# A change to a kernel

A Trainium2 kernel in Tile for eight cores. Each change is traced through the code before it is run; then its result is given, and at the end why.

## The inputs

From the reference program:

~~~python
kernel_name = 'mk_adaln_d1_jaxref_r4_884b7f'
~~~

The reference program's inputs, by name, type and shape, before any split over the cores:

~~~text
L0_attn_x: bfloat16 [2, 1024, 512]
L0_attn_Wq: bfloat16 [512, 2048]
L0_attn_Wk: bfloat16 [512, 512]
L0_attn_Wv: bfloat16 [512, 512]
L0_attn_Wo: bfloat16 [2048, 512]
L0_ffn_w_gate_up: bfloat16 [4096, 512]
L0_ffn_w_proj: bfloat16 [512, 2048]
L0_c: bfloat16 [2, 512]
L0_wmod: bfloat16 [512, 3072]
~~~

## The kernel

This version passes the check below.

~~~python
import ml_dtypes
import numpy as np
import concourse.bass as bass
import concourse.tile as tile
from concourse import mybir
BF = mybir.dt.bfloat16
F32 = mybir.dt.float32
AF = mybir.ActivationFunctionType
ALU = mybir.AluOpType
AX = mybir.AxisListType
EIGHT = ("core_a", "core_b", "hbm")
GROUPS = [list(range(8))]
S = 1024
def input_shard_spec():
    return {
        "L0_attn_x": (None, EIGHT, None),
        "L0_attn_Wq": (None, EIGHT),
        "L0_attn_Wk": (None, EIGHT),
        "L0_attn_Wv": (None, EIGHT),
        "L0_ffn_w_gate_up": (EIGHT, None),
        "L0_ffn_w_proj": (None, EIGHT),
        "L0_wmod": (None, EIGHT),
    }
def _tables():
    half = 32
    inv = 1.0 / 10000.0 ** (np.arange(half, dtype=np.float32) / half)
    ang = np.arange(S, dtype=np.float32)[:, None] * inv[None, :].astype(np.float32)
    cos = np.cos(ang).T
    sin = np.sin(ang).T
    c = np.tile(cos, (4, 1))
    s = np.concatenate([-sin, sin, -sin, sin], axis=0)
    ident = np.eye(128, dtype=np.float32)
    perm = ident[:, np.arange(128) ^ 32]
    cst = np.concatenate([ident, perm], axis=1)
    rope = np.concatenate([c, s], axis=1)
    return cst.astype(ml_dtypes.bfloat16), rope.astype(ml_dtypes.bfloat16)
class Steps:
    def __init__(self):
        self.now = 0
        self.due = []
    def later(self, delay, fn):
        self.due.append((self.now + delay, fn))
    def tick(self):
        self.now += 1
        run = [f for t, f in self.due if t <= self.now]
        self.due = [(t, f) for t, f in self.due if t > self.now]
        for f in run:
            f()
    def drain(self):
        while self.due:
            self.tick()
def kernel(tc, ins, outs):
    nc = tc.nc
    x, wq, wk, wv, wo = (ins["L0_attn_" + n] for n in ("x", "Wq", "Wk", "Wv", "Wo"))
    wgu, wpr, cin, wmod = (ins[n] for n in ("L0_ffn_w_gate_up", "L0_ffn_w_proj", "L0_c", "L0_wmod"))
    out = outs[0]
    cst_np, rope_np = _tables()
    cst_d = nc.inline_tensor(cst_np, name="cst_tab")
    rope_d = nc.inline_tensor(rope_np, name="rope_tab")
    V, A, G, T = nc.vector, nc.scalar, nc.gpsimd, nc.tensor
    SYNC = mybir.DependencyInfo(mybir.DependencyClass.Sync, mybir.DependencyReason.DATA)
    st = Steps()
    later = st.later
    with (
        tc.sbuf_pool(name="const", bufs=1) as cp,
        tc.sbuf_pool(name="work", bufs=2) as wp,
        tc.sbuf_pool(name="pw", bufs=3) as pw,
        tc.psum_pool(name="ps_s", bufs=2) as ps_s,
        tc.psum_pool(name="ps_o", bufs=2) as ps_o,
        tc.psum_pool(name="ps_g", bufs=2) as ps_g,
    ):
        def gbank(dt=F32, shape=(128, 512)):
            return ps_g.tile(list(shape), dt, name="g", tag="g")
        def ctile(shape, dt, name):
            return cp.tile(shape, dt, name=name)
        xs = [ctile([128, 512], BF, f"xs{b}") for b in range(2)]
        cst = ctile([128, 256], BF, "cst")
        c8 = ctile([8, 128], BF, "c8")
        wqkv = ctile([128, 4, 448], BF, "wqkv")
        rope = ctile([128, 2, S], BF, "rope")
        wo_sb = ctile([128, 16, 512], BF, "wo_sb")
        zmine = [ctile([128, 512], BF, f"zm{b}") for b in range(2)]
        zall = [ctile([128, 8, 512], BF, f"za{b}") for b in range(2)]
        mmine = ctile([128, 12], BF, "mmine")
        mall = ctile([128, 8, 12], BF, "mall")
        wg_a = ctile([128, 8, 4, 512], BF, "wg_a")
        wp_a = ctile([128, 8, 2, 512], BF, "wp_a")
        ot = [ctile([128, 8, 256], BF, f"ot{b}") for b in range(2)]
        at = [ctile([128, 8, 256], BF, f"at{b}") for b in range(2)]
        ones = ctile([128, 128], BF, "ones")
        neghalf = ctile([128, 1], F32, "neghalf")
        qT = [ctile([128, 2, S], BF, f"qT{b}") for b in range(2)]
        kz = [ctile([128, 2, S], BF, f"kz{b}") for b in range(2)]
        v1 = [ctile([128, 8, 65], BF, f"v1{b}") for b in range(2)]
        mod = ctile([128, 24, 2], F32, "mod")
        gbc = ctile([128, 2, 2, 512], BF, "gbc")
        wb = [ctile([128, 4, 448], BF, f"wb{b}") for b in range(2)]
        ident, perm = cst[:, 0:128], cst[:, 128:256]
        early_cm = tc.sbuf_pool(name="early", bufs=1)
        ep = early_cm.__enter__()
        wm = ep.tile([128, 4, 384], BF, name="wm")
        wg_in = ep.tile([128, 4, 512], BF, name="wg_in")
        wp_in = ep.tile([128, 4, 256], BF, name="wp_in")
        wg_m = ep.tile([128, 4, 512], BF, name="wg_m")
        wp_m = ep.tile([128, 2, 512], BF, name="wp_m")
        shared = [t[:] for t in (*zall, mall, wg_a, wp_a, *at)]
        with (
            tc.manual_schedule(),
            tc.collective(replica_groups=GROUPS, shared_outs=shared, sems=11) as cc,
        ):
            sem = iter(cc.sems)
            def exchange(dst, src, **pat):
                s_ = next(sem)
                inc = cc.remote_dma_broadcast_einops(dst, src, remote_sem=s_, **pat)
                return cc.wait_inc(s_, inc, acquire=[dst])
            nc.sync.dma_start(out=xs[0][:], in_=x[0])
            nc.scalar.dma_start(out=c8[:], in_=cin[:, :].rearrange("b (k p) -> (b k) p", p=128))
            nc.scalar.dma_start(out=cst[:, 0:128], in_=cst_d[:, 0:128])
            nc.sync.dma_start(out=wm[:], in_=wmod[:, :].rearrange("(k p) n -> p k n", p=128))
            nc.scalar.dma_start(out=wg_in[:], in_=wgu[:, :].rearrange("(t p) d -> p t d", p=128))
            nc.sync.dma_start(out=xs[1][:], in_=x[1])
            nc.sync.dma_start(out=wqkv[:, :, 0:256], in_=wq[:, :].rearrange("(k p) n -> p k n", p=128))
            nc.scalar.dma_start(out=wqkv[:, :, 256:320], in_=wk[:, :].rearrange("(k p) n -> p k n", p=128))
            nc.scalar.dma_start(out=wqkv[:, :, 384:448], in_=wv[:, :].rearrange("(k p) n -> p k n", p=128))
            zero = ctile([128, 512], BF, "zero")
            V.memset(zero[:], 0.0)
            for b in range(2):
                V.memset(kz[b][64:128, 0, :], 0.0)
                V.memset(kz[b][0:64, 1, :], 0.0)
            G.memset(neghalf[:], -0.5)
            G.memset(ones[:], 1.0)
            for b in range(2):
                G.memset(v1[b][:, :, 64:65], 1.0)
            def warm(n):
                w_ = ps_o.tile([128, 512], F32, name="warm", tag="o")
                for _ in range(n):
                    T.matmul(w_[:], lhsT=zero[:, 0:128], rhs=zero[:], start=True, stop=True)
            def rstd(var_ap, mul, eps, name):
                ve = wp.tile([128, 1], F32, name="ve_" + name, tag="ve")
                V.tensor_scalar(out=ve[:], in0=var_ap, scalar1=mul, scalar2=eps, op0=ALU.mult, op1=ALU.add)
                rs = wp.tile([128, 1], F32, name="rs_" + name, tag="rs")
                G.tensor_tensor(out=rs[:], in0=ve[:], in1=neghalf[:], op=ALU.pow)
                return rs
            def ln_stats(src, name):
                s6 = wp.tile([128, 6], F32, name="st_" + name, tag="st")
                V.bn_stats(out=s6[:], in_=src)
                mv = wp.tile([128, 2], F32, name="mv_" + name, tag="mv")
                V.bn_aggr(out=mv[:], in_=s6[:])
                return mv, rstd(mv[:, 1:2], 1.0, 1e-5, name)
            def ln_apply(src, dst, mv, rs):
                return V.tensor_scalar(out=dst, in0=src, scalar1=mv[:, 0:1], scalar2=rs[:], op0=ALU.subtract, op1=ALU.mult)
            def transpose4(src_chunks):
                pt = gbank(BF, (128, 4, 128))
                for i, s_ in enumerate(src_chunks):
                    T.transpose(pt[:, i, :], s_, ident)
                return pt
            v3 = lambda a: a.rearrange("p (g e) -> p g e", e=64)
            def quant(src, n, name):
                ng = n // 64
                sc = wp.tile([128, 4 * ng], F32, name="sc" + name, tag="sc")
                scb = ctile([128, 4 * ng], BF, "scb" + name)
                th = ctile([128, 4 * ng], F32, "th" + name)
                dst = ep.tile([128, 4, n], BF, name="q" + name)
                def scales():
                    V.tensor_reduce(out=sc[:], in_=src[:].rearrange("p t (g e) -> p (t g) e", e=64),
                                    axis=AX.X, op=ALU.add, apply_absolute_value=True)
                    V.tensor_scalar(out=scb[:], in0=sc[:], scalar1=1.0 / 64.0, scalar2=1e-8, op0=ALU.mult, op1=ALU.max)
                    V.tensor_scalar(out=th[:], in0=scb[:], scalar1=0.501953125, scalar2=None, op0=ALU.mult)
                def tern(t):
                    bc = lambda a: a[:, t * ng:(t + 1) * ng].unsqueeze(2).broadcast_to([128, ng, 64])
                    ab = ep.tile([128, n], BF, name="ab" + name, tag="ab", bufs=4)
                    A.activation(ab[:], src[:, t, :], AF.Abs)
                    sg = ep.tile([128, n], BF, name="sg" + name, tag="sg", bufs=4)
                    A.activation(sg[:], src[:, t, :], AF.Sign)
                    G.tensor_tensor(out=v3(sg[:]), in0=v3(sg[:]), in1=bc(scb[:]), op=ALU.mult)
                    G.tensor_tensor(out=v3(ab[:]), in0=v3(ab[:]), in1=bc(th[:]), op=ALU.subtract)
                    later(1, lambda: V.scalar_tensor_tensor(out=dst[:, t, :], in0=ab[:], scalar=0.0, in1=sg[:], op0=ALU.is_gt, op1=ALU.mult))
                return scales, tern, dst
            g_scales, g_tern, qg = quant(wg_in, 512, "g")
            p_scales, p_tern, qp = quant(wp_in, 256, "p")
            def flip(q_, c, dst):
                pt = transpose4([q_[:, t, c * 128:(c + 1) * 128] for t in range(4)])
                later(1, lambda: A.copy(dst[:, c, :], pt[:].rearrange("p a b -> p (a b)")))
            zt = [wp.tile([128, 512], BF, name=f"z{b}", tag="z") for b in range(2)]
            warm(8)
            m0 = ln_stats(xs[0][:], "a0")
            ln_apply(xs[0][:], zt[0][:], *m0)
            cps = ps_o.tile([128, 8], BF, name="cps", tag="o")
            T.transpose(cps[:], c8[:], ident[0:8, 0:8])
            pt = transpose4([zt[0][:, i * 128:(i + 1) * 128] for i in range(4)])
            ct = ctile([128, 8], BF, "ct")
            V.tensor_copy(ct[:], cps[:])
            cth = ctile([128, 8], F32, "cth")
            A.activation(cth[:], ct[:], AF.Tanh, scale=0.5)
            V.tensor_copy(zmine[0][:], pt[:].rearrange("p a b -> p (a b)"))
            exchange(zall[0][:], zmine[0][:], repeat="R p f -> S p R f")
            cs1 = ctile([128, 8], F32, "cs1")
            V.scalar_tensor_tensor(out=cs1[:], in0=cth[:], scalar=1.0, in1=ct[:], op0=ALU.add, op1=ALU.mult)
            csil = ctile([128, 2, 4], BF, "csil")
            V.tensor_scalar(out=csil[:].rearrange("p b k -> p (b k)"), in0=cs1[:], scalar1=0.5, scalar2=None, op0=ALU.mult)
            mps = ps_o.tile([128, 3, 2], F32, name="mps", tag="o")
            for i in range(3):
                for k in range(4):
                    T.matmul(mps[:, i, :], lhsT=wm[:, k, i * 128:(i + 1) * 128], rhs=csil[:, :, k], start=(k == 0), stop=(k == 3))
            mflat = mps[:].rearrange("p a b -> p (a b)")
            V.tensor_copy(mmine[:, 0:6], mflat)
            m_done = V.tensor_tensor(out=mmine[:, 6:12], in0=mflat, in1=mmine[:, 0:6], op=ALU.subtract)
            exchange(mall[:], mmine[:], repeat="R p f -> S p R f")
            m1 = ln_stats(xs[1][:], "a1")
            g_scales()
            V.tensor_copy(wqkv[:, :, 320:384], wqkv[:, :, 256:320])
            warm(8)
            def after(dma, inst):
                tc.add_manual_dep(dma.ins, inst.ins.name, SYNC, reason="keep the DMA engines free for the exchange")
            after(nc.sync.dma_start(out=cst[:, 128:256], in_=cst_d[:, 128:256]), m_done)
            after(nc.sync.dma_start(out=rope[:], in_=rope_d[:, :].rearrange("p (t s) -> p t s", t=2)), m_done)
            after(nc.sync.dma_start(out=wp_in[:], in_=wpr[:, :].rearrange("(t p) h -> p t h", p=128)), m_done)
            def z1_part():
                ln_apply(xs[1][:], zt[1][:], *m1)
                pt1 = transpose4([zt[1][:, i * 128:(i + 1) * 128] for i in range(4)])
                A.copy(zmine[1][:], pt1[:].rearrange("p a b -> p (a b)"))
                exchange(zall[1][:], zmine[1][:], repeat="R p f -> S p R f")
            for t in range(3):
                g_tern(t)
            V.tensor_tensor(out=mod[:].rearrange("p (r i) b -> p r (i b)", i=3), in0=mall[:, :, 0:6], in1=mall[:, :, 6:12], op=ALU.add)
            sab = ctile([128, 4, 2], BF, "sab")
            V.tensor_copy(sab[:], mod[:, 0:4, :])
            cap = ctile([128, 4, 2], F32, "cap")
            V.tensor_scalar(out=cap[:], in0=mod[:, 4:8, :], scalar1=1.0, scalar2=None, op0=ALU.add)
            def scale_w(b):
                for k in range(4):
                    if k % 2:
                        A.activation(wb[b][:, k, :], wqkv[:, k, :], AF.Copy, scale=cap[:, k, b:b + 1])
                    else:
                        V.tensor_scalar(out=wb[b][:, k, :], in0=wqkv[:, k, :], scalar1=cap[:, k, b:b + 1], scalar2=None, op0=ALU.mult)
            scale_w(0)
            bps = ps_o.tile([128, 3, 2], F32, name="bps", tag="o")
            for m in range(3):
                for k in range(4):
                    T.matmul(bps[:, m, :], lhsT=wqkv[:, k, m * 128:(m + 1) * 128], rhs=sab[:, k, :], start=(k == 0), stop=(k == 3))
            qb = ctile([128, 3, 2], F32, "qb")
            V.tensor_copy(qb[:], bps[:])
            bvp = ps_o.tile([1, 2, 64], F32, name="bvp", tag="o")
            for b in range(2):
                for k in range(4):
                    T.matmul(bvp[:, b, :], lhsT=sab[:, k, b:b + 1], rhs=wqkv[:, k, 384:448], start=(k == 0), stop=(k == 3))
            bv = ctile([1, 2, 64], BF, "bv")
            V.tensor_copy(bv[:], bvp[:])
            cbp = ctile([128, 4, 2], F32, "cbp")
            gate = ctile([128, 2, 4, 2], F32, "gate")
            def gates():
                V.tensor_scalar(out=cbp[:], in0=mod[:, 16:20, :], scalar1=1.0, scalar2=None, op0=ALU.add)
                for gi, base in ((0, 8), (1, 20)):
                    src = mod[:, base:base + 4, :]
                    gs = wp.tile([128, 4, 2], F32, name=f"gs{gi}", tag="gs")
                    V.tensor_scalar(out=gs[:], in0=src, scalar1=0.0, scalar2=2.0, op0=ALU.is_ge, op1=ALU.mult)
                    ng_ = wp.tile([128, 4, 2], F32, name=f"gn{gi}", tag="gn")
                    V.tensor_scalar(out=ng_[:], in0=src, scalar1=-1.0, scalar2=None, op0=ALU.mult)
                    ga_ = wp.tile([128, 4, 2], F32, name=f"gab{gi}", tag="gab")
                    V.tensor_tensor(out=ga_[:], in0=ng_[:], in1=src, op=ALU.max)
                    V.tensor_scalar(out=ga_[:], in0=ga_[:], scalar1=0.25, scalar2=0.5 if gi else 1.0, op0=ALU.max, op1=ALU.mult)
                    V.scalar_tensor_tensor(out=gate[:, gi, :, :], in0=gs[:], scalar=-1.0, in1=ga_[:], op0=ALU.add, op1=ALU.mult)
            def gate_rows(b, gi):
                dg = wp.tile([128, 4, 128], BF, name="dg", tag="dg")
                for k in range(4):
                    V.tensor_scalar(out=dg[:, k, :], in0=ident, scalar1=gate[:, gi, k, b:b + 1], scalar2=None, op0=ALU.mult)
                def mm():
                    gp = gbank()
                    T.matmul(gp[:], lhsT=ones[:], rhs=dg[:].rearrange("p a b -> p (a b)"), start=True, stop=True)
                    later(1, lambda: A.copy(gbc[:, b, gi, :], gp[:]))
                later(1, mm)
            def qkv_atoms(b, half, on_act):
                za = zall[b]
                r0 = half * 4
                ts = slice(half * 512, half * 512 + 512)
                def qk(m):
                    pp = gbank()
                    for k in range(4):
                        T.matmul(pp[:], lhsT=wb[b][:, k, m * 128:(m + 1) * 128], rhs=za[:, r0:r0 + 4, k * 128:(k + 1) * 128],
                                 start=(k == 0), stop=(k == 3))
                    qs = wp.tile([128, 512], BF, name="qs", tag="qs")
                    t1 = wp.tile([128, 512], BF, name="t1", tag="t1")
                    t2 = wp.tile([128, 512], BF, name="t2", tag="t2")
                    def evac():
                        if on_act:
                            A.activation(qs[:], pp[:], AF.Identity, bias=qb[:, m, b:b + 1])
                        else:
                            V.tensor_scalar(out=qs[:], in0=pp[:], scalar1=qb[:, m, b:b + 1], scalar2=None, op0=ALU.add)
                        later(1, rot)
                    def rot():
                        pr = gbank()
                        T.matmul(pr[:], lhsT=perm, rhs=qs[:], start=True, stop=True)
                        G.tensor_tensor(out=t1[:], in0=qs[:], in1=rope[:, 0, ts], op=ALU.mult)
                        V.tensor_tensor(out=t2[:], in0=pr[:], in1=rope[:, 1, ts], op=ALU.mult)
                        if m < 2:
                            V.tensor_tensor(out=qT[b][:, m, ts], in0=t1[:], in1=t2[:], op=ALU.add)
                        else:
                            for hf in range(2):
                                ps = slice(64 * hf, 64 * hf + 64)
                                V.tensor_tensor(out=kz[b][ps, hf, ts], in0=t1[ps, :], in1=t2[ps, :], op=ALU.add)
                    later(1, evac)
                def vv():
                    vp = gbank(F32, (128, 4, 64))
                    for j in range(4):
                        for k in range(4):
                            T.matmul(vp[:, j, :], lhsT=za[:, r0 + j, k * 128:(k + 1) * 128], rhs=wb[b][:, k, 384:448], start=(k == 0), stop=False)
                        T.matmul(vp[:, j, :], lhsT=ones[0:1, :], rhs=bv[:, b, :], start=False, stop=True)
                    later(1, lambda: V.tensor_copy(v1[b][:, r0:r0 + 4, 0:64], vp[:]))
                nop = lambda: None
                return [lambda: qk(2), nop, lambda: qk(0), nop, lambda: qk(1), nop, vv]
            t12 = ctile([128, 2, 512], BF, "t12")
            t22 = ctile([128, 2, 512], BF, "t22")
            def qkv_all(b):
                za = zall[b]
                def proj(m):
                    pp = ps_s.tile([128, 2, 512], F32, name="pp", tag="s")
                    for k in range(4):
                        for hf in range(2):
                            T.matmul(pp[:, hf, :], lhsT=wb[b][:, k, m * 128:(m + 1) * 128],
                                     rhs=za[:, 4 * hf:4 * hf + 4, k * 128:(k + 1) * 128], start=(k == 0), stop=(k == 3))
                    qs = wp.tile([128, 2, 512], BF, name="qs2", tag="qs2")
                    A.activation(qs[:], pp[:], AF.Identity, bias=qb[:, m, b:b + 1])
                    return qs
                def rot(m, qs):
                    t1 = t12
                    V.tensor_tensor(out=t1[:], in0=qs[:], in1=rope[:, 0, :].rearrange("p (a s) -> p a s", a=2), op=ALU.mult)
                    t2 = t22
                    for hf in range(2):
                        pr = gbank()
                        T.matmul(pr[:], lhsT=perm, rhs=qs[:, hf, :], start=True, stop=True)
                        V.tensor_tensor(out=t2[:, hf, :], in0=pr[:], in1=rope[:, 1, hf * 512:hf * 512 + 512], op=ALU.mult)
                    fl = lambda a: a.rearrange("p a s -> p (a s)")
                    if m < 2:
                        V.tensor_tensor(out=qT[b][:, m, :], in0=fl(t1[:]), in1=fl(t2[:]), op=ALU.add)
                    else:
                        for hf in range(2):
                            ps = slice(64 * hf, 64 * hf + 64)
                            V.tensor_tensor(out=kz[b][ps, hf, :], in0=fl(t1[ps]), in1=fl(t2[ps]), op=ALU.add)
                def vv(half):
                    vp = ps_o.tile([128, 4, 64], F32, name="vp", tag="o")
                    for j in range(4):
                        for k in range(4):
                            T.matmul(vp[:, j, :], lhsT=za[:, half * 4 + j, k * 128:(k + 1) * 128], rhs=wb[b][:, k, 384:448], start=(k == 0), stop=False)
                        T.matmul(vp[:, j, :], lhsT=ones[0:1, :], rhs=bv[:, b, :], start=False, stop=True)
                    A.copy(v1[b][:, half * 4:half * 4 + 4, 0:64], vp[:])
                s2 = proj(2)
                g_tern(3)
                s0 = proj(0)
                rot(2, s2)
                s1 = proj(1)
                rot(0, s0)
                st.drain()
                vv(0)
                z1_part()
                vv(1)
                rot(1, s1)
                for c in range(4):
                    flip(qg, c, wg_m)
                    st.tick()
            fst = [{} for _ in range(2)]
            def wo_atoms(b):
                F = fst[b]
                def mm(j0):
                    if j0 == 0:
                        F["wop"] = gbank()
                    for j in range(j0, j0 + 4):
                        T.matmul(F["wop"][:], lhsT=at[b][:, j // 2, (j % 2) * 128:(j % 2) * 128 + 128], rhs=wo_sb[:, j, :],
                                 start=(j == 0), stop=(j == 15))
                    if j0 == 12:
                        later(1, ln2)
                def ln2():
                    x1 = F["x1"] = lp.tile([128, 512], F32, name=f"x1{b}")
                    V.tensor_tensor(out=x1[:], in0=F["wop"][:], in1=gbc[:, b, 0, :], op=ALU.mult)
                    V.tensor_tensor(out=x1[:], in0=x1[:], in1=xs[b][:], op=ALU.add)
                    mv, rs = ln_stats(x1[:], f"f{b}")
                    def fin():
                        z2 = wp.tile([128, 512], BF, name="z2", tag="z")
                        ln_apply(x1[:], z2[:], mv, rs)
                        later(1, lambda: tr(z2))
                    later(1, fin)
                def tr(z2):
                    pt = transpose4([z2[:, i * 128:(i + 1) * 128] for i in range(4)])
                    h2 = F["h2"] = lp.tile([128, 4, 128], BF, name=f"h2{b}")
                    def ev():
                        for k in range(4):
                            V.tensor_scalar(out=h2[:, k, :], in0=pt[:, k, :], scalar1=cbp[:, k, b:b + 1],
                                            scalar2=mod[:, 12 + k, b:b + 1], op0=ALU.mult, op1=ALU.add)
                    later(1, ev)
                return [lambda j=j: mm(j) for j in (0, 4, 8, 12)]
            def gu_atoms(b, wide, sq_eng):
                F = fst[b]
                def half(pg, hc, i0):
                    for i in (i0, i0 + 1):
                        r, o_ = (hc + i) // 4, ((hc + i) % 4) * 128
                        for k in range(4):
                            T.matmul(pg[:, i, :], lhsT=wg_a[:, r, k, o_:o_ + 128], rhs=F["h2"][:, k, :], start=(k == 0), stop=(k == 3))
                def gate_done():
                    pg = F["pg"]
                    th = wp.tile([128, 4, 128], BF, name="th", tag="th")
                    u = F["u"] = wp.tile([128, 4, 128], BF, name="u", tag="u")
                    def a1():
                        A.activation(th[:], pg, AF.Tanh, scale=0.5)
                        later(1, lambda: V.scalar_tensor_tensor(out=u[:], in0=th[:], scalar=1.0, in1=pg, op0=ALU.add, op1=ALU.mult))
                    later(0 if wide else 1, a1)
                def up_done(j):
                    pu, u = F["pu"], F["u"]
                    if j == 0:
                        F["hh"] = lp.tile([128, 16, 128], BF, name=f"hh{b}", tag="hh")
                        F["sq"] = lp.tile([128, 16, 128], BF, name=f"sq{b}", tag="sq")
                    hh, sq = F["hh"], F["sq"]
                    js = slice(4 * j, 4 * j + 4)
                    def a1():
                        V.tensor_tensor(out=hh[:, js, :], in0=u[:], in1=pu, op=ALU.mult)
                        if sq_eng is A:
                            A.activation(sq[:, js, :], hh[:, js, :], AF.Square)
                        else:
                            G.tensor_tensor(out=sq[:, js, :], in0=hh[:, js, :], in1=hh[:, js, :], op=ALU.mult)
                    later(1, a1)
                def atom(j, w):
                    if w == 0 and wide:
                        t_ = ps_s.tile([128, 2, 4, 128], F32, name="gu", tag="s")
                        F["pg"], F["pu"] = t_[:, 0], t_[:, 1]
                    elif not wide and w % 2 == 0:
                        F["pg" if w == 0 else "pu"] = gbank(F32, (128, 4, 128))[:]
                    if w < 2:
                        half(F["pg"], 4 * j, 2 * w)
                        if w == 1:
                            gate_done()
                    else:
                        half(F["pu"], 16 + 4 * j, 2 * (w - 2))
                        if w == 3:
                            up_done(j)
                return [lambda j=j, w=w: atom(j, w) for j in range(4) for w in range(4)]
            def proj_atoms(b):
                F = fst[b]
                def mm(c, j0):
                    cs_ = slice(256 * c, 256 * c + 256)
                    if j0 == 0:
                        F["yp", c] = gbank(F32, (128, 256))
                    for j in range(j0, j0 + 8):
                        T.matmul(F["yp", c][:], lhsT=F["hh"][:, j, :], rhs=wp_a[:, j // 2, j % 2, cs_], start=(j == 0), stop=(j == 15))
                    if j0 == 8:
                        later(1, lambda: fin(c))
                def ss():
                    sp_ = ps_o.tile([128, 1], F32, name="sp", tag="o")
                    for j in range(16):
                        T.matmul(sp_[:], lhsT=F["sq"][:, j, :], rhs=ones[:, 0:1], start=(j == 0), stop=(j == 15))
                    def r():
                        F["rr"] = rstd(sp_[:], 1.0 / 8192.0, float(np.finfo(np.float32).eps), f"r{b}")
                    later(1, r)
                def fin(c):
                    cs_ = slice(256 * c, 256 * c + 256)
                    y1 = wp.tile([128, 256], F32, name="y1", tag="y1")
                    V.scalar_tensor_tensor(out=y1[:], in0=F["yp", c][:], scalar=F["rr"][:], in1=gbc[:, b, 1, cs_], op0=ALU.mult, op1=ALU.mult)
                    y = wp.tile([128, 256], BF, name="y", tag="y")
                    V.tensor_tensor(out=y[:], in0=y1[:], in1=F["x1"][:, cs_], op=ALU.add)
                    dst = zall[b][:].rearrange("p r f -> p (r f)").rearrange("p (c r f) -> p c r f", c=2, r=8)[:, c]
                    exchange(dst, y[:], repeat="R p f -> S p R f")
                    nc.sync.dma_start(out=out[b].rearrange("(r p) f -> p r f", p=128)[:, :, cs_], in_=dst)
                return [lambda c=c, j=j: mm(c, j) for c in range(2) for j in (0, 8)], ss
            groups = []
            for b in range(2):
                for qi in range(8):
                    for g0 in range(0, qi + 1, 2):
                        groups.append((b, qi, g0, min(2, qi + 1 - g0)))
            stile, ptile, otile = {}, {}, {}
            def emit_s(i):
                b, qi, g0, n = groups[i]
                s_ = stile[i] = ps_s.tile([128, 2, 2, 2, 128], F32, name="s", tag="s")
                for kk in range(n):
                    ks = slice((g0 + kk) * 128, (g0 + kk + 1) * 128)
                    for hf in range(2):
                        T.matmul(s_[:, kk, hf, :, :], lhsT=kz[b][:, hf, ks], rhs=qT[b][:, :, qi * 128:(qi + 1) * 128], start=True, stop=True)
            def emit_exp(i):
                n = groups[i][3]
                p_ = ptile[i] = pw.tile([128, 2, 2, 2, 128], BF, name="p", tag="p")
                A.activation(p_[:, 0:n], stile.pop(i)[:, 0:n], AF.Exp, scale=0.125)
            def emit_mask(i):
                b, qi, g0, n = groups[i]
                if g0 + n == qi + 1:
                    pd = ptile[i][:, n - 1].rearrange("p a b c -> p (a b) c")
                    G.affine_select(out=pd, in_=pd, pattern=[[0, 4], [1, 128]], base=0, channel_multiplier=-1,
                                    compare_op=ALU.is_ge, fill=0.0)
            def emit_pv(i):
                b, qi, g0, n = groups[i]
                if g0 == 0:
                    otile[b, qi] = ps_o.tile([128, 4, 65], F32, name="o", tag="o")
                o, p_ = otile[b, qi], ptile.pop(i)
                for kk in range(n):
                    kb = g0 + kk
                    for h in range(4):
                        T.matmul(o[:, h, :], lhsT=p_[:, kk, h % 2, h // 2, :], rhs=v1[b][:, kb, :],
                                 start=(kb == 0 and h == 0), stop=(kb == qi), skip_group_check=True)
                if g0 + n == qi + 1:
                    later(1, lambda: normalize(b, qi))
            def normalize(b, qi):
                o = otile.pop((b, qi))
                rc = wp.tile([128, 4], F32, name="rc", tag="rc")
                V.reciprocal(out=rc[:], in_=o[:, :, 64])
                on = wp.tile([128, 4, 64], BF, name="on", tag="on")
                V.tensor_tensor(out=on[:], in0=o[:, :, 0:64], in1=rc[:].unsqueeze(2).broadcast_to([128, 4, 64]), op=ALU.mult)
                def tr():
                    op = ps_o.tile([128, 2, 128], BF, name="op", tag="o")
                    for c in range(2):
                        T.transpose(op[:, c, :], on[:, 2 * c:2 * c + 2, :].rearrange("p a b -> p (a b)"), ident)
                    def ev():
                        V.tensor_copy(ot[b][:, qi, :], op[:].rearrange("p a b -> p (a b)"))
                        if qi == 7:
                            exchange(at[b][:], ot[b][:], rearrange="R p S f -> S p R f")
                    later(1, ev)
                later(1, tr)
            def run(atoms):
                for a in atoms:
                    st.tick()
                    a()
            qkv_all(0)
            exchange(wg_a[:], wg_m[:], repeat="R p c h -> S p R c h")
            w_fill = [p_scales] + [lambda t=t: p_tern(t) for t in range(4)]
            w_flip = [lambda c=c: flip(qp, c, wp_m) for c in range(2)]
            def send_w():
                exchange(wp_a[:], wp_m[:], repeat="R p c h -> S p R c h")
                for h in range(4):
                    nc.sync.dma_start(out=wo_sb[:, 4 * h:4 * h + 4, :], in_=wo[512 * h:512 * (h + 1), :].rearrange("(j p) n -> p j n", p=128))
            g_rows = [gates] + [lambda b=b, gi=gi: gate_rows(b, gi) for b in range(2) for gi in range(2)]
            fills = {0: [], 1: []}
            nb = len(groups) // 2
            seq0 = [[] for _ in range(nb)]
            for k, a in enumerate(w_fill):
                seq0[min(nb - 1, k)].append(a)
            for k, a in enumerate(w_flip):
                seq0[7 + k].append(a)
            seq0[9].append(send_w)
            seq0[0].append(lambda: scale_w(1))
            q1 = qkv_atoms(1, 0, False) + qkv_atoms(1, 1, False)
            for k, a in enumerate(q1):
                seq0[min(nb - 1, 2 + k)].append(a)
            for k, a in enumerate(g_rows):
                seq0[min(nb - 1, 13 + k)].append(a)
            emit_s(0)
            late = None
            for i in range(nb):
                if i + 1 < nb:
                    emit_s(i + 1)
                emit_exp(i)
                st.tick()
                emit_mask(i)
                if i > 0:
                    emit_pv(i - 1)
                for a in seq0[i]:
                    a()
            emit_pv(nb - 1)
            st.drain()
            early_cm.__exit__(None, None, None)
            late_cm = tc.sbuf_pool(name="late", bufs=1, reuse_waits="tile")
            lp = late_cm.__enter__()
            gu0 = gu_atoms(0, False, G)
            f0 = wo_atoms(0) + [lambda: None] * 6 + gu0[:8]
            seq1 = [[] for _ in range(nb)]
            for k, a in enumerate(f0):
                seq1[min(nb - 1, 3 + (k * (nb - 3)) // len(f0))].append(a)
            emit_s(nb)
            for i in range(nb, 2 * nb):
                if i + 1 < 2 * nb:
                    emit_s(i + 1)
                emit_exp(i)
                st.tick()
                emit_mask(i)
                if i > nb:
                    emit_pv(i - 1)
                for a in seq1[i - nb]:
                    a()
            emit_pv(2 * nb - 1)
            run(gu0[8:])
            p0, ss0 = proj_atoms(0)
            run(wo_atoms(1))
            run(p0[:1] + [ss0] + p0[1:])
            st.drain()
            run(gu_atoms(1, True, A))
            p1, ss1 = proj_atoms(1)
            st.drain()
            run(p1[:1] + [ss1] + p1[1:])
            st.drain()
            late_cm.__exit__(None, None, None)
~~~

## The check

Each version is built for the chip and then run in the instruction-level simulator with its race detector on. The run must end, and the outputs must be finite and agree with the reference within bounds. A version can fail by a data race, a semaphore race, a deadlock, NaN or inf, wrong values, a read of memory that it has not written, or a refusal by the build. The simulator fills memory that was never written with NaN and refuses most reads of bytes that still belong to an earlier tile. Tile gives a tile its slot at its first write; tiles of one tag take their slots in the order in which the code first writes them, while other ready work may be reordered; a deadlock over slots is found when the kernel is built.

## Change 1, to the kernel above

~~~diff
--- before.py
+++ after.py
@@ -65,10 +65,11 @@
         tc.sbuf_pool(name="const", bufs=1) as cp,
         tc.sbuf_pool(name="work", bufs=2) as wp,
         tc.sbuf_pool(name="pw", bufs=3) as pw,
-        tc.psum_pool(name="ps_s", bufs=2) as ps_s,
         tc.psum_pool(name="ps_o", bufs=2) as ps_o,
         tc.psum_pool(name="ps_g", bufs=2) as ps_g,
     ):
+        s_cm = tc.psum_pool(name="ps_s", bufs=2)
+        ps_s = s_cm.__enter__()
         def gbank(dt=F32, shape=(128, 512)):
             return ps_g.tile(list(shape), dt, name="g", tag="g")
         def ctile(shape, dt, name):
@@ -89,9 +90,9 @@
         at = [ctile([128, 8, 256], BF, f"at{b}") for b in range(2)]
         ones = ctile([128, 128], BF, "ones")
         neghalf = ctile([128, 1], F32, "neghalf")
-        qT = [ctile([128, 2, S], BF, f"qT{b}") for b in range(2)]
-        kz = [ctile([128, 2, S], BF, f"kz{b}") for b in range(2)]
-        v1 = [ctile([128, 8, 65], BF, f"v1{b}") for b in range(2)]
+        qT = [[ctile([128, 2, 512], BF, f"qT{b}{h}") for h in range(2)] for b in range(2)]
+        kz = [[ctile([128, 2, 512], BF, f"kz{b}{h}") for h in range(2)] for b in range(2)]
+        v1 = [[ctile([128, 4, 65], BF, f"v1{b}{h}") for h in range(2)] for b in range(2)]
         mod = ctile([128, 24, 2], F32, "mod")
         gbc = ctile([128, 2, 2, 512], BF, "gbc")
         wb = [ctile([128, 4, 448], BF, f"wb{b}") for b in range(2)]
@@ -103,7 +104,7 @@
         wp_in = ep.tile([128, 4, 256], BF, name="wp_in")
         wg_m = ep.tile([128, 4, 512], BF, name="wg_m")
         wp_m = ep.tile([128, 2, 512], BF, name="wp_m")
-        shared = [t[:] for t in (*zall, mall, wg_a, wp_a, *at)]
+        shared = [t[:] for t in (*zall, mall, wg_a, wp_a, *at, *ot)]
         with (
             tc.manual_schedule(),
             tc.collective(replica_groups=GROUPS, shared_outs=shared, sems=11) as cc,
@@ -125,12 +126,14 @@
             zero = ctile([128, 512], BF, "zero")
             V.memset(zero[:], 0.0)
             for b in range(2):
-                V.memset(kz[b][64:128, 0, :], 0.0)
-                V.memset(kz[b][0:64, 1, :], 0.0)
+                for h in range(2):
+                    V.memset(kz[b][h][64:128, 0, :], 0.0)
+                    V.memset(kz[b][h][0:64, 1, :], 0.0)
             G.memset(neghalf[:], -0.5)
             G.memset(ones[:], 1.0)
             for b in range(2):
-                G.memset(v1[b][:, :, 64:65], 1.0)
+                for h in range(2):
+                    G.memset(v1[b][h][:, :, 64:65], 1.0)
             def warm(n):
                 w_ = ps_o.tile([128, 512], F32, name="warm", tag="o")
                 for _ in range(n):
@@ -161,23 +164,25 @@
                 scb = ctile([128, 4 * ng], BF, "scb" + name)
                 th = ctile([128, 4 * ng], F32, "th" + name)
                 dst = ep.tile([128, 4, n], BF, name="q" + name)
+                ab = [ep.tile([128, n], BF, name="ab" + name, tag="ab", bufs=4) for t in range(4)]
+                sg = [ep.tile([128, n], BF, name="sg" + name, tag="sg", bufs=4) for t in range(4)]
+                def red(t0, t1):
+                    V.tensor_reduce(out=sc[:, t0 * ng:t1 * ng], in_=src[:, t0:t1, :].rearrange("p t (g e) -> p (t g) e", e=64),
+                                    axis=AX.X, op=ALU.add, apply_absolute_value=True)
                 def scales():
-                    V.tensor_reduce(out=sc[:], in_=src[:].rearrange("p t (g e) -> p (t g) e", e=64),
-                                    axis=AX.X, op=ALU.add, apply_absolute_value=True)
                     V.tensor_scalar(out=scb[:], in0=sc[:], scalar1=1.0 / 64.0, scalar2=1e-8, op0=ALU.mult, op1=ALU.max)
                     V.tensor_scalar(out=th[:], in0=scb[:], scalar1=0.501953125, scalar2=None, op0=ALU.mult)
-                def tern(t):
+                def act(t):
+                    A.activation(ab[t][:], src[:, t, :], AF.Abs)
+                    A.activation(sg[t][:], src[:, t, :], AF.Sign)
+                def pool(t):
                     bc = lambda a: a[:, t * ng:(t + 1) * ng].unsqueeze(2).broadcast_to([128, ng, 64])
-                    ab = ep.tile([128, n], BF, name="ab" + name, tag="ab", bufs=4)
-                    A.activation(ab[:], src[:, t, :], AF.Abs)
-                    sg = ep.tile([128, n], BF, name="sg" + name, tag="sg", bufs=4)
-                    A.activation(sg[:], src[:, t, :], AF.Sign)
-                    G.tensor_tensor(out=v3(sg[:]), in0=v3(sg[:]), in1=bc(scb[:]), op=ALU.mult)
-                    G.tensor_tensor(out=v3(ab[:]), in0=v3(ab[:]), in1=bc(th[:]), op=ALU.subtract)
-                    later(1, lambda: V.scalar_tensor_tensor(out=dst[:, t, :], in0=ab[:], scalar=0.0, in1=sg[:], op0=ALU.is_gt, op1=ALU.mult))
-                return scales, tern, dst
-            g_scales, g_tern, qg = quant(wg_in, 512, "g")
-            p_scales, p_tern, qp = quant(wp_in, 256, "p")
+                    G.tensor_tensor(out=v3(sg[t][:]), in0=v3(sg[t][:]), in1=bc(scb[:]), op=ALU.mult)
+                    G.tensor_tensor(out=v3(ab[t][:]), in0=v3(ab[t][:]), in1=bc(th[:]), op=ALU.subtract)
+                def fin(t):
+                    V.scalar_tensor_tensor(out=dst[:, t, :], in0=ab[t][:], scalar=0.0, in1=sg[t][:], op0=ALU.is_gt, op1=ALU.mult)
+                return red, scales, act, pool, fin, dst
+            g_red, g_scales, g_act, g_pool, g_fin, qg = quant(wg_in, 512, "g")
             def flip(q_, c, dst):
                 pt = transpose4([q_[:, t, c * 128:(c + 1) * 128] for t in range(4)])
                 later(1, lambda: A.copy(dst[:, c, :], pt[:].rearrange("p a b -> p (a b)")))
@@ -207,21 +212,22 @@
             m_done = V.tensor_tensor(out=mmine[:, 6:12], in0=mflat, in1=mmine[:, 0:6], op=ALU.subtract)
             exchange(mall[:], mmine[:], repeat="R p f -> S p R f")
             m1 = ln_stats(xs[1][:], "a1")
-            g_scales()
-            V.tensor_copy(wqkv[:, :, 320:384], wqkv[:, :, 256:320])
-            warm(8)
+            g_red(0, 2)
+            ln_apply(xs[1][:], zt[1][:], *m1)
+            g_red(2, 4)
+            pt1 = transpose4([zt[1][:, i * 128:(i + 1) * 128] for i in range(4)])
+            for t in range(4):
+                g_act(t)
+                if t == 1:
+                    A.copy(zmine[1][:], pt1[:].rearrange("p a b -> p (a b)"))
+            A.copy(wqkv[:, :, 320:384], wqkv[:, :, 256:320])
+            warm(16)
             def after(dma, inst):
                 tc.add_manual_dep(dma.ins, inst.ins.name, SYNC, reason="keep the DMA engines free for the exchange")
             after(nc.sync.dma_start(out=cst[:, 128:256], in_=cst_d[:, 128:256]), m_done)
             after(nc.sync.dma_start(out=rope[:], in_=rope_d[:, :].rearrange("p (t s) -> p t s", t=2)), m_done)
             after(nc.sync.dma_start(out=wp_in[:], in_=wpr[:, :].rearrange("(t p) h -> p t h", p=128)), m_done)
-            def z1_part():
-                ln_apply(xs[1][:], zt[1][:], *m1)
-                pt1 = transpose4([zt[1][:, i * 128:(i + 1) * 128] for i in range(4)])
-                A.copy(zmine[1][:], pt1[:].rearrange("p a b -> p (a b)"))
-                exchange(zall[1][:], zmine[1][:], repeat="R p f -> S p R f")
-            for t in range(3):
-                g_tern(t)
+            exchange(zall[1][:], zmine[1][:], repeat="R p f -> S p R f")
             V.tensor_tensor(out=mod[:].rearrange("p (r i) b -> p r (i b)", i=3), in0=mall[:, :, 0:6], in1=mall[:, :, 6:12], op=ALU.add)
             sab = ctile([128, 4, 2], BF, "sab")
             V.tensor_copy(sab[:], mod[:, 0:4, :])
@@ -234,6 +240,9 @@
                     else:
                         V.tensor_scalar(out=wb[b][:, k, :], in0=wqkv[:, k, :], scalar1=cap[:, k, b:b + 1], scalar2=None, op0=ALU.mult)
             scale_w(0)
+            g_scales()
+            for t in range(4):
+                g_pool(t)
             bps = ps_o.tile([128, 3, 2], F32, name="bps", tag="o")
             for m in range(3):
                 for k in range(4):
@@ -293,11 +302,11 @@
                         G.tensor_tensor(out=t1[:], in0=qs[:], in1=rope[:, 0, ts], op=ALU.mult)
                         V.tensor_tensor(out=t2[:], in0=pr[:], in1=rope[:, 1, ts], op=ALU.mult)
                         if m < 2:
-                            V.tensor_tensor(out=qT[b][:, m, ts], in0=t1[:], in1=t2[:], op=ALU.add)
+                            V.tensor_tensor(out=qT[b][half][:, m, :], in0=t1[:], in1=t2[:], op=ALU.add)
                         else:
                             for hf in range(2):
                                 ps = slice(64 * hf, 64 * hf + 64)
-                                V.tensor_tensor(out=kz[b][ps, hf, ts], in0=t1[ps, :], in1=t2[ps, :], op=ALU.add)
+                                V.tensor_tensor(out=kz[b][half][ps, hf, :], in0=t1[ps, :], in1=t2[ps, :], op=ALU.add)
                     later(1, evac)
                 def vv():
                     vp = gbank(F32, (128, 4, 64))
@@ -305,7 +314,7 @@
                         for k in range(4):
                             T.matmul(vp[:, j, :], lhsT=za[:, r0 + j, k * 128:(k + 1) * 128], rhs=wb[b][:, k, 384:448], start=(k == 0), stop=False)
                         T.matmul(vp[:, j, :], lhsT=ones[0:1, :], rhs=bv[:, b, :], start=False, stop=True)
-                    later(1, lambda: V.tensor_copy(v1[b][:, r0:r0 + 4, 0:64], vp[:]))
+                    later(1, lambda: V.tensor_copy(v1[b][half][:, :, 0:64], vp[:]))
                 nop = lambda: None
                 return [lambda: qk(2), nop, lambda: qk(0), nop, lambda: qk(1), nop, vv]
             t12 = ctile([128, 2, 512], BF, "t12")
@@ -329,34 +338,28 @@
                         pr = gbank()
                         T.matmul(pr[:], lhsT=perm, rhs=qs[:, hf, :], start=True, stop=True)
                         V.tensor_tensor(out=t2[:, hf, :], in0=pr[:], in1=rope[:, 1, hf * 512:hf * 512 + 512], op=ALU.mult)
-                    fl = lambda a: a.rearrange("p a s -> p (a s)")
-                    if m < 2:
-                        V.tensor_tensor(out=qT[b][:, m, :], in0=fl(t1[:]), in1=fl(t2[:]), op=ALU.add)
-                    else:
-                        for hf in range(2):
-                            ps = slice(64 * hf, 64 * hf + 64)
-                            V.tensor_tensor(out=kz[b][ps, hf, :], in0=fl(t1[ps]), in1=fl(t2[ps]), op=ALU.add)
+                    for half in range(2):
+                        if m < 2:
+                            V.tensor_tensor(out=qT[b][half][:, m, :], in0=t1[:, half, :], in1=t2[:, half, :], op=ALU.add)
+                        else:
+                            for hf in range(2):
+                                ps = slice(64 * hf, 64 * hf + 64)
+                                V.tensor_tensor(out=kz[b][half][ps, hf, :], in0=t1[ps, half, :], in1=t2[ps, half, :], op=ALU.add)
                 def vv(half):
                     vp = ps_o.tile([128, 4, 64], F32, name="vp", tag="o")
                     for j in range(4):
                         for k in range(4):
                             T.matmul(vp[:, j, :], lhsT=za[:, half * 4 + j, k * 128:(k + 1) * 128], rhs=wb[b][:, k, 384:448], start=(k == 0), stop=False)
                         T.matmul(vp[:, j, :], lhsT=ones[0:1, :], rhs=bv[:, b, :], start=False, stop=True)
-                    A.copy(v1[b][:, half * 4:half * 4 + 4, 0:64], vp[:])
+                    A.copy(v1[b][half][:, :, 0:64], vp[:])
                 s2 = proj(2)
-                g_tern(3)
                 s0 = proj(0)
                 rot(2, s2)
                 s1 = proj(1)
                 rot(0, s0)
-                st.drain()
                 vv(0)
-                z1_part()
                 vv(1)
                 rot(1, s1)
-                for c in range(4):
-                    flip(qg, c, wg_m)
-                    st.tick()
             fst = [{} for _ in range(2)]
             def wo_atoms(b):
                 F = fst[b]
@@ -417,11 +420,9 @@
                             G.tensor_tensor(out=sq[:, js, :], in0=hh[:, js, :], in1=hh[:, js, :], op=ALU.mult)
                     later(1, a1)
                 def atom(j, w):
-                    if w == 0 and wide:
-                        t_ = ps_s.tile([128, 2, 4, 128], F32, name="gu", tag="s")
-                        F["pg"], F["pu"] = t_[:, 0], t_[:, 1]
-                    elif not wide and w % 2 == 0:
-                        F["pg" if w == 0 else "pu"] = gbank(F32, (128, 4, 128))[:]
+                    if w % 2 == 0:
+                        t_ = wide.tile([128, 4, 128], F32, name="gu", tag="t") if wide else gbank(F32, (128, 4, 128))
+                        F["pg" if w == 0 else "pu"] = t_[:]
                     if w < 2:
                         half(F["pg"], 4 * j, 2 * w)
                         if w == 1:
@@ -454,7 +455,7 @@
                     V.scalar_tensor_tensor(out=y1[:], in0=F["yp", c][:], scalar=F["rr"][:], in1=gbc[:, b, 1, cs_], op0=ALU.mult, op1=ALU.mult)
                     y = wp.tile([128, 256], BF, name="y", tag="y")
                     V.tensor_tensor(out=y[:], in0=y1[:], in1=F["x1"][:, cs_], op=ALU.add)
-                    dst = zall[b][:].rearrange("p r f -> p (r f)").rearrange("p (c r f) -> p c r f", c=2, r=8)[:, c]
+                    dst = (ot[b], at[b])[c][:]
                     exchange(dst, y[:], repeat="R p f -> S p R f")
                     nc.sync.dma_start(out=out[b].rearrange("(r p) f -> p r f", p=128)[:, :, cs_], in_=dst)
                 return [lambda c=c, j=j: mm(c, j) for c in range(2) for j in (0, 8)], ss
@@ -468,9 +469,11 @@
                 b, qi, g0, n = groups[i]
                 s_ = stile[i] = ps_s.tile([128, 2, 2, 2, 128], F32, name="s", tag="s")
                 for kk in range(n):
-                    ks = slice((g0 + kk) * 128, (g0 + kk + 1) * 128)
+                    kb = g0 + kk
+                    ks = slice(kb % 4 * 128, kb % 4 * 128 + 128)
+                    q_ = slice(qi % 4 * 128, qi % 4 * 128 + 128)
                     for hf in range(2):
-                        T.matmul(s_[:, kk, hf, :, :], lhsT=kz[b][:, hf, ks], rhs=qT[b][:, :, qi * 128:(qi + 1) * 128], start=True, stop=True)
+                        T.matmul(s_[:, kk, hf, :, :], lhsT=kz[b][kb // 4][:, hf, ks], rhs=qT[b][qi // 4][:, :, q_], start=True, stop=True)
             def emit_exp(i):
                 n = groups[i][3]
                 p_ = ptile[i] = pw.tile([128, 2, 2, 2, 128], BF, name="p", tag="p")
@@ -489,7 +492,7 @@
                 for kk in range(n):
                     kb = g0 + kk
                     for h in range(4):
-                        T.matmul(o[:, h, :], lhsT=p_[:, kk, h % 2, h // 2, :], rhs=v1[b][:, kb, :],
+                        T.matmul(o[:, h, :], lhsT=p_[:, kk, h % 2, h // 2, :], rhs=v1[b][kb // 4][:, kb % 4, :],
                                  start=(kb == 0 and h == 0), stop=(kb == qi), skip_group_check=True)
                 if g0 + n == qi + 1:
                     later(1, lambda: normalize(b, qi))
@@ -514,28 +517,34 @@
                     st.tick()
                     a()
             qkv_all(0)
-            exchange(wg_a[:], wg_m[:], repeat="R p c h -> S p R c h")
-            w_fill = [p_scales] + [lambda t=t: p_tern(t) for t in range(4)]
-            w_flip = [lambda c=c: flip(qp, c, wp_m) for c in range(2)]
-            def send_w():
+            p_red, p_scales, p_act, p_pool, p_fin, qp = quant(wp_in, 256, "p")
+            def send_g():
+                exchange(wg_a[:], wg_m[:], repeat="R p c h -> S p R c h")
+            def send_p():
                 exchange(wp_a[:], wp_m[:], repeat="R p c h -> S p R c h")
-                for h in range(4):
-                    nc.sync.dma_start(out=wo_sb[:, 4 * h:4 * h + 4, :], in_=wo[512 * h:512 * (h + 1), :].rearrange("(j p) n -> p j n", p=128))
-            g_rows = [gates] + [lambda b=b, gi=gi: gate_rows(b, gi) for b in range(2) for gi in range(2)]
-            fills = {0: [], 1: []}
+            def p_start():
+                p_red(0, 4)
+                p_scales()
+            def p_two(t):
+                p_act(t)
+                p_pool(t)
+            for h in range(4):
+                nc.sync.dma_start(out=wo_sb[:, 4 * h:4 * h + 4, :], in_=wo[512 * h:512 * (h + 1), :].rearrange("(j p) n -> p j n", p=128))
             nb = len(groups) // 2
             seq0 = [[] for _ in range(nb)]
-            for k, a in enumerate(w_fill):
-                seq0[min(nb - 1, k)].append(a)
-            for k, a in enumerate(w_flip):
-                seq0[7 + k].append(a)
-            seq0[9].append(send_w)
-            seq0[0].append(lambda: scale_w(1))
-            q1 = qkv_atoms(1, 0, False) + qkv_atoms(1, 1, False)
-            for k, a in enumerate(q1):
-                seq0[min(nb - 1, 2 + k)].append(a)
-            for k, a in enumerate(g_rows):
-                seq0[min(nb - 1, 13 + k)].append(a)
+            seq1 = [[] for _ in range(nb)]
+            def put(seq, at_, atoms, every=1):
+                for k, a in enumerate(atoms):
+                    seq[min(nb - 1, at_ + k // every)].append(a)
+            put(seq0, 0, [lambda t=t: g_fin(t) for t in range(4)], 2)
+            put(seq0, 2, [lambda c=c: flip(qg, c, wg_m) for c in range(4)] + [lambda: None, send_g])
+            put(seq0, 1, [lambda: scale_w(1)])
+            put(seq0, 4, qkv_atoms(1, 0, False))
+            put(seq0, 8, [p_start] + [lambda t=t: p_two(t) for t in range(4)])
+            put(seq0, 13, [lambda t=t: p_fin(t) for t in range(4)], 2)
+            put(seq0, 16, [lambda c=c: flip(qp, c, wp_m) for c in range(2)] + [lambda: None, send_p])
+            put(seq0, 13, qkv_atoms(1, 1, False))
+            put(seq1, 0, [gates] + [lambda b=b, gi=gi: gate_rows(b, gi) for gi in range(2) for b in range(2)])
             emit_s(0)
             late = None
             for i in range(nb):
@@ -553,11 +562,9 @@
             early_cm.__exit__(None, None, None)
             late_cm = tc.sbuf_pool(name="late", bufs=1, reuse_waits="tile")
             lp = late_cm.__enter__()
-            gu0 = gu_atoms(0, False, G)
-            f0 = wo_atoms(0) + [lambda: None] * 6 + gu0[:8]
-            seq1 = [[] for _ in range(nb)]
-            for k, a in enumerate(f0):
-                seq1[min(nb - 1, 3 + (k * (nb - 3)) // len(f0))].append(a)
+            gu0 = gu_atoms(0, None, G)
+            put(seq1, 5, wo_atoms(0))
+            put(seq1, 12, gu0[:8])
             emit_s(nb)
             for i in range(nb, 2 * nb):
                 if i + 1 < 2 * nb:
@@ -571,13 +578,17 @@
                     a()
             emit_pv(2 * nb - 1)
             run(gu0[8:])
+            s_cm.__exit__(None, None, None)
+            t_cm = tc.psum_pool(name="ps_t", bufs=4, reuse_waits="tile")
+            ps_t = t_cm.__enter__()
             p0, ss0 = proj_atoms(0)
             run(wo_atoms(1))
             run(p0[:1] + [ss0] + p0[1:])
             st.drain()
-            run(gu_atoms(1, True, A))
+            run(gu_atoms(1, ps_t, A))
             p1, ss1 = proj_atoms(1)
             st.drain()
             run(p1[:1] + [ss1] + p1[1:])
             st.drain()
+            t_cm.__exit__(None, None, None)
             late_cm.__exit__(None, None, None)
~~~

### Trace

1. Hunks, in order.
 - `ps_s` is opened by hand through `s_cm`, last of the PSUM pools.
 - `qT`, `kz` and `v1` become two half-tiles per batch; memsets follow.
 - `ot` joins `shared`.
 - `quant` splits into `red, scales, act, pool, fin`, with tiles `ab[t]`, `sg[t]` (tags "ab" and "sg", 4 slots).
 - Batch 1's LN, transposes and `exchange(zall[1]...)` move ahead of the `mod` read; the K duplicate goes to ScalarE; `warm(16)`.
 - `g_scales` and `g_pool` move behind `scale_w(0)`.
 - `qkv_atoms`, `qkv_all`, `emit_s` and `emit_pv` index the halves; flips leave `qkv_all`.
 - The wide `gu` tiles come from `ps_t`, one bank each.
 - The y exchange lands in `ot[b]` and `at[b]` instead of `zall[b]`.
 - `seq0` and `seq1` are refilled through `put`.
 - `s_cm` closes and `ps_t` (4 slots) opens before `proj_atoms(0)`.

2. PSUM total. An `s` tile is 2·2·2·128 fp32 = 4096 bytes, two banks; two slots make 4 banks. `ps_o` and `ps_g` hold 2 each, so 8 of 8. After `s_cm.__exit__`, `ps_t` takes four 2 KiB tiles = 4 banks, again 8. `s_cm` was entered last of the PSUM pools, so it closes from the top. `late_cm` lies in SBUF.
 Is `ps_s` touched after closing? Its users are `proj` in `qkv_all` and `emit_s`, both earlier; `gu_atoms(0, None, G)` uses `gbank`. Old readers are covered by `reuse_waits="tile"`, the form already used for `late`.

3. Half-tiles. qi=0, kb=0: `kz[b][0][:, hf, 0:128]`, `qT[b][0][:, :, 0:128]`. qi=5, kb=3: `qT[b][1]` columns 128:256, `kz[b][0]` columns 384:512. qi=7, kb=7: half 1, columns 384:512 of both. `v1[b][kb // 4][:, kb % 4, :]` has index at most 3 of 4.
 Are all bytes written? `kz` gets zeros in [64:128, 0] and [0:64, 1] of both halves, and `rot` writes the other two quarters. Column 64 of each `v1` half gets 1.0, and the copy fills 0:64. Names such as `qT01` and `v110` are distinct. SBUF growth is padding only.

4. Quantisation of g. `g_red(0, 2)` fills `sc[:, 0:16]` and `g_red(2, 4)` fills `sc[:, 16:32]`; `g_scales` reads all 32 afterwards. `g_act` writes `ab[t]` and `sg[t]` for t=0..3 before `g_pool(t)` changes them in place, and `g_fin(t)` reads them at seq0[0] (t=0,1) and seq0[1] (t=2,3).
 p's tiles share the four slots. Could `p_act(0)` at seq0[9] wait for ever? It needs g's `ab[0]` released, whose last accessor `g_fin(0)` is emitted at seq0[0], so the wait ends.

5. Weight flips. nb = 1+1+2+2+3+3+4+4 = 20. Flips of g run at i=2..5, after all four `g_fin`; their copies run at ticks 3..6, and `send_g` is at i=7. For p: start 8, `p_two` 9..12, `p_fin` 13 and 14, flips 16 and 17, copies by tick 18, `send_p` at 19. Each source is complete in the code before it is sent.

6. Tag "g", two slots, is the likely place for a cycle.
 i=4: the flip's `pt` and then the `pp` of `qk(2)`. Tick 5 copies `pt` and evacuates `pp`; flip 3 takes the freed slot. Tick 6: `rot` runs first and its `pr` takes the slot of `pp`, already evacuated; then `pt` 3 is copied and `qk(0)` takes that slot.
 Second half: `qk` at 13, 15, 17, `vv` at 19. Tick 17: `pr` takes the slot of `qk(0)`, evacuated at tick 16; `pt` is copied; flip 1 takes that slot; `qk(1)` takes the one that `t2` has read. Every first write finds its predecessor's reader emitted earlier, so no cycle forms.

7. seq1. `gates` at 0, `gate_rows` at 1..4, their matmuls at ticks 2..5, copies at 3..6. `wo_atoms(0)` at 5..8; `wop` stays live until `ln2` at tick 9. At tick 5 the copy of the third `gp` precedes the fourth matmul, and `wop` takes the third's slot. `fin` is at tick 10, `tr` at 11, `ev` at 12. `gu0[0]` is at 12 and atoms follow the tick, so `F["h2"]` exists and is written. `gbc[:, 0, 0]` and `cbp` are ready by then. `gu0[7]` falls on 19.

8. Early engine order. `transpose4` for batch 1 follows `ln_apply`; ScalarE copies `pt1` after `g_act(1)`, and the exchange follows. `scale_w(0)` reads columns 320:384 after ScalarE's copy, a tracked dependency. The removed `st.drain()` in `qkv_all` guarded only deferred `tern` work, which is gone. `qs2` has two slots: `proj(1)` needs the one that `rot(2, s2)` reads, emitted before it.

9. Semaphores. Exchanges: zall[0], mall, zall[1], wg_a, wp_a, at[0], at[1] and four of y: 7 + 4 = 11, equal to `sems=11`. One semaphore per exchange leaves no shared count.

10. Landing y in `ot[b]`. Can a peer overwrite bytes that this core is still sending? The all-to-all sends slice S of `ot[b]` to core S, and core C later writes slot C here. C sends y only after its `wo` matmuls acquired `at[b]`, so slice C has already arrived there. The send's read of its source must also be tracked locally, since `y` rotates through two slots over four exchanges.

11. Landing y in `at[b]`. Can core C write slot C of this core's `at[b]` while this core's `wo` matmuls read it? For b=0, C's `proj` sits behind `wo_atoms(1)` on TensorE, which needs `at[1]` from this core; here the `wo_atoms(0)` matmuls at i=5..8 precede the last PV matmuls, and MATMULs complete in program order, as the Trainium skill's TensorE page states. That is ordered by data.
 For b=1 no such chain exists: C's y does not depend on this core's `wo_atoms(1)`.
 What remains is the receiver's ready signal. A collective has ready signals for which its peers wait, and `at` and `ot` are both in `shared`, with dependencies tracked on the destination tiles. The body of `remote_dma_broadcast_einops` is not printed; on the printed lines the signal follows the `wo` reads.

12. Wide gate-up for b=1. Order is pg0, pu0, pg1, pu1 and so on over four slots; the fifth write needs pg0, whose Tanh and multiply are emitted one and two ticks after its second atom. `pg` and `pu` are captured locally in `gate_done` and `up_done`, so later reassignment does no harm. `hh` of b=1 follows `proj` of b=0.

13. Weighing. No slot cycle, unwritten read, illegal operand or count mismatch appears. The riskiest new access is the remote write of y(1,1) into `at[1]`, closed by `shared = [... *at, *ot]` with the collective's ready signals; a cross-core race there is the remaining doubt. The forecast is that the version passes.

Verdict before the run: it passes the check (chance of passing: 75 in 100).

### Result

The version failed with a data race.

~~~text
concourse.bass_interp.WorkerRaceCondition: Worker process crashed during simulation: 1 (exit code 1), 2 (exit code 1), 3 (exit code 1), 4 (exit code 1), 5 (exit code 1), 6 (exit code 1), 7 (exit code 1), 8 (exit code 1)
Worker 1 raised bass_rust.RaceCondition: Multi-core race on ot1_128: prior op issued by core 0, current op issued by core 4 (detected on core 0)
WRITE(ot1_128) without proper synchronization with prior op READ(ot1_128) that updates DMAHOSTGEN3_88 to 32, but this WRITE only waited on DMAHOSTGEN3_88 >= 16. The prior op reads the source of core 0's remote-DMA group 7: 8 of 8 directions arrived; core 0 semaphore 107: arrival value 2, this WRITE is ordered after 0; core 4 semaphore 107: arrival value 4, this WRITE is ordered after 16; core 3 semaphore 107: arrival value 4, this WRITE is ordered after 0; core 5 semaphore 107: arrival value 4, this WRITE is ordered after 0; core 1 semaphore 107: arrival value 4, this WRITE is ordered after 0; [cut]
Prior Instruction I-1582 :  PL RemoteDMABroadcastHostgenTriggerAnt wait:S[DVE_88]>=175 out=[dt.bfloat16@at1_130_set:[[2048, 128], [1, 2048]]] in=[dt.bfloat16@ot1_128_set:[[2048, 128], [1, 2048]]] contiguous_bytes=512 remote_sem=107 remote_sem_name=collective_6_88 local_sem_update=SyncUpdate(sync_type='semaphore', id=127, ant_name='DMAHOSTGEN3_88', update_mode='sem-add-imm', update_value=16, update_reg=None) src_stride_d=512 src_stride_i=262144 src_stride_j=0 dst_stride_s=512 dst_stride_i=262144 dst_stride_j=0 dim_i=128 dim_j=1 dst_shared=False cce=0 cce_dtype=0 replica_group_size=8 port_peer_o [cut]
[cut]
~~~

## Trying a fix

Core 4 writes y(1,0) into core 0's `ot1` while core 0's group 7, I-1582, may still read `ot1` to fill everyone's `at1`. That read ends at DMAHOSTGEN3_88 = 32; the write is ordered only after 16. Core 4 has seen its own semaphore 107 reach 16, but 0 on cores 0, 3, 5 and 1; the list is cut. So core 0's slice reached core 4, while nothing proves the other directions. `dst = (ot[b], at[b])[c][:]` set this off. It also lets y(1,1) meet a peer's `wo_atoms(1)` reads of `at[1]`. Batch 0 is closed: y(0) follows all `at[1]` arrivals, each after its sender's `wo_atoms(0)`. Batch 1 needs a buffer finished before its owner sends `ot[1]`; `zall[1]` is, its last readers being the batch 1 projections.

~~~diff
--- before.py
+++ after.py
@@ -105,5 +105,5 @@
         wg_m = ep.tile([128, 4, 512], BF, name="wg_m")
         wp_m = ep.tile([128, 2, 512], BF, name="wp_m")
-        shared = [t[:] for t in (*zall, mall, wg_a, wp_a, *at, *ot)]
+        shared = [t[:] for t in (*zall, mall, wg_a, wp_a, *at, ot[0])]
         with (
             tc.manual_schedule(),
@@ -456,5 +456,8 @@
                     y = wp.tile([128, 256], BF, name="y", tag="y")
                     V.tensor_tensor(out=y[:], in0=y1[:], in1=F["x1"][:, cs_], op=ALU.add)
-                    dst = (ot[b], at[b])[c][:]
+                    if b == 0:
+                        dst = (ot[0], at[0])[c][:]
+                    else:
+                        dst = zall[1][:].rearrange("p r f -> p (r f)").rearrange("p (c r f) -> p c r f", c=2, r=8)[:, c]
                     exchange(dst, y[:], repeat="R p f -> S p R f")
                     nc.sync.dma_start(out=out[b].rearrange("(r p) f -> p r f", p=128)[:, :, cs_], in_=dst)
~~~

Every core's `zall[1]` reads precede its `ot[1]` send, and every y(1) follows all eight `at[1]` arrivals, so both batch 1 landings are ordered by data. The two halves of `zall[1]` are disjoint, as in the passing kernel. Batch 0 keeps the new landing. The exchange count stays 11 and no space is added. The remaining risk is a hidden fault in the last stores or the four-slot `ps_t` phase; a pass is likely. Chance of passing: 88 in 100.

The patched version passed the check.

The run confirms that batch 1's y can land in the halves of `zall[1]` and batch 0's in `ot[0]` and `at[0]`; the patched version was not run on a chip. For the check the patch cures the fault and adds no wait. It gives up the new landing for batch 1 only. The cut hides the failing instruction, but in the printed code y(1,0) is the only remote write into `ot[1]`. No run tested y(1,1) in `at[1]`, or the removal of `ot[1]` from `shared`, alone.

## Why change 1 failed

The deciding rule is read off the message: eight directions stand under one prior READ, and being ordered after one of them does not close it. Before the change y landed in `zall[b]`, which is no remote source and whose projection matmuls precede each core's `at[1]` send.

Core 4 writes only its own slot, whose data had already reached core 4. The detector objects because it holds the whole source read open.

On a chip. Only the checker objects to this; by the code and the pages no harm to the result on a chip follows (not run).

The trace in hindsight. Step 10 reached the right buffer and proved slot C's bytes safe. It then closed with "The send's read of its source must also be tracked locally, since `y` rotates through two slots". Local tracking orders core 0's own rewrites. It was assumed to bind core 4's write too.

The printed code shows `ot[1]` as one source for eight receivers. Asking which of the other seven deliveries core 4 knows of would have exposed the gap. The same question clears `ot[0]`: each peer's `at[1]` send comes after its own `wo_atoms(0)`, which waited for its `at[0]`, so a core that holds all eight `at[1]` pushes knows of every earlier delivery. Batch 1 has no later exchange whose arrivals its y sends wait for, to play that part.

Step 11's "on the printed lines the signal follows the `wo` reads" rests on no printed line. Its worry about y(1,1) in `at[1]` was not run as a separate fault; the patched version avoids it. Step 13 ranked `at[1]` first and treated membership in `shared` as closing it, yet `ot` stood in `shared` too and the race was still reported. Steps 2, 6 and 9, on the banks, the slots of tag "g" and the count of 11, hold.

To carry over. When a change lands peers' pushes in a buffer that was itself the source of an earlier eight-way send, check what orders each push after the whole send. Arrival of the writer's own slice satisfies the bytes but not this detector.
